# A change to a kernel

A Trainium2 kernel in raw Bass. Each change is traced through the code before it is run; then its result is given, and at the end why.

## The inputs

From the reference program:

~~~python
kernel_name = 'mk_dlrm_tower_d1_rec_r8_d1bef4'
~~~

The reference program's inputs, by name, type and shape:

~~~text
dense_ctx: float32 [2048, 16]
ids: int32 [2048, 26]
tbl_0: float32 [1250, 32]
tbl_1: float32 [1250, 32]
tbl_2: float32 [125000, 32]
tbl_3: float32 [125000, 32]
tbl_4: float32 [1000, 32]
tbl_5: float32 [1250, 32]
tbl_6: float32 [1250, 32]
tbl_7: float32 [1000, 32]
tbl_8: float32 [1250, 32]
tbl_9: float32 [1000, 32]
tbl_10: float32 [1250, 32]
tbl_11: float32 [12500, 32]
tbl_12: float32 [1250, 32]
tbl_13: float32 [12500, 32]
tbl_14: float32 [1250, 32]
tbl_15: float32 [125000, 32]
tbl_16: float32 [1250, 32]
tbl_17: float32 [1250, 32]
tbl_18: float32 [1250, 32]
tbl_19: float32 [1000, 32]
tbl_20: float32 [125000, 32]
tbl_21: float32 [12500, 32]
tbl_22: float32 [125000, 32]
tbl_23: float32 [12500, 32]
tbl_24: float32 [1000, 32]
tbl_25: float32 [1250, 32]
W_top1: float32 [272, 512]
b_top1: float32 [512]
W_top2: float32 [512, 256]
b_top2: float32 [256]
W_top3: float32 [256, 1]
L0_rec_W1: float32 [128, 26, 26]
L0_rec_b1: float32 [128]
L0_rec_W2: float32 [128, 128, 26]
L0_rec_b2: float32 [128]
~~~

## The kernel

This version passes the check below. Parts that the changes do not touch are left out, as marked.

~~~python
from contextlib import ExitStack
import concourse.bass as bass
from concourse import mybir
fp32 = mybir.dt.float32
int32 = mybir.dt.int32
bf16 = mybir.dt.bfloat16
fp32r = mybir.dt.float32r
ALU = mybir.AluOpType
ACT = mybir.ActivationFunctionType
NP = 128
B, F, K = 2048, 26, 32
H = 128
ND = 16
N1, N2 = 512, 256
TILES = B // NP
Q = NP // K
GROUPS = NP // Q
HALF = GROUPS // 2
UNIT = 2
UNITS = GROUPS // UNIT
BANK = 512
HF = F // 2
def tri(r):
    return r * (r + 1) // 2
NPAIR = tri(HF)
CONST = NPAIR
FIELD0 = 96
ROWS = FIELD0 + HF
ONE = F
TS = F + 1
LOW = 64
UPPER = CONST + 1 - LOW
SMALL = 7
TALL = 10
P28, N28 = 0, HF - 1
NU_LAST, MU_SMALL, MU_TALL = 0, 1, 1 + SMALL
P1, N1S = P28 + N28, 4
CROSS = [(0, 4), (4, 7), (7, 10), (10, 13)]
ONE_UPPER = [(1, 3), (2, 3)]
NPACK = P1 + N1S
KP = 96 + UPPER
V_ONE, V_P1 = 0, 1
V_OTHER = V_P1 + N1S
V_OWN = V_OTHER + HF
V_P28 = V_OWN + HF - SMALL
NV = V_P28 + N28
PARTS = 3
SHORTS = 10
PER_BANK = 5
PACED = 11
def short_fields(rows):
    return sorted(range(F), key=lambda f: rows[f])[:SHORTS]
def build(nc, dense_ctx, ids, short_ids, tables, W_top1, b_top1, W_top2, b_top2, W_top3, W1, b1, W2, b2, out):
    ctx = ExitStack()
    with ctx:
        def sb(name, shape, dt=fp32):
            return ctx.enter_context(nc.sbuf_tensor(name, shape, dt))
        def sem(name):
            return ctx.enter_context(nc.semaphore(name))
        SHORT = short_fields([table.shape[0] for table in tables])
        short_rows_of = [tables[f].shape[0] for f in SHORT]
        SIZES = sorted(set(short_rows_of))
        CHUNK = max(n for n in range(1, NP + 1) if all(size % n == 0 for size in SIZES))
        CHUNKS = [size // CHUNK for size in SIZES]
        OF_SIZE = [[o for o in range(SHORTS) if short_rows_of[o] == size] for size in SIZES]
        FIRST_CHUNK = [sum(rows // CHUNK for rows in short_rows_of[:o]) for o in range(SHORTS + 1)]
        ALL_CHUNKS = FIRST_CHUNK[SHORTS]
        assert all(short_rows_of[o] <= short_rows_of[o + 1] for o in range(SHORTS - 1))
        BY_CHUNK = [min(o for o in range(SHORTS) if short_rows_of[o] > c * CHUNK) for c in range(CHUNKS[-1])]
        ONEHOT_AT = [sum(SHORTS - BY_CHUNK[d] for d in range(c)) for c in range(CHUNKS[-1] + 1)]
        BY_FIELD = sorted(SHORT)
        ROW_PARTS = [BY_FIELD[j:j + PER_BANK] for j in range(0, SHORTS, PER_BANK)]
# ... lines 73 to 76 left out
        PAIRS_SIZE, PACK_SIZE = 2 * HALF * 2 * ROWS, NPACK * NP
        work = sb("work", [NP, PAIRS_SIZE + PACK_SIZE])
        pairs = work[:, 0:PAIRS_SIZE].rearrange("p (n g c x) -> p n g c x", n=2, g=HALF, c=2)
        packs = work[:, PAIRS_SIZE:PAIRS_SIZE + PACK_SIZE].rearrange("p (s b) -> p s b", s=NPACK)
        t_area = sb("t_area", [NP, 2 * 2 * TS * NP])
        tsum = t_area[:, :].rearrange("p (n s b) -> p n s b", n=2, s=2 * TS)
        v = sb("v", [NP, NV, H])
        ident = sb("ident", [NP, NP])
        top1_hi, top1_lo = (sb(f"top1_{part}", [NP, 2, N1], fp32r) for part in ("hi", "lo"))
        top1d = sb("top1d", [3 * K, N1 + N2], fp32r)
        top2_hi, top2_lo = (sb(f"top2_{part}", [NP, N1 // NP, N2], fp32r) for part in ("hi", "lo"))
        top3 = sb("top3", [NP, N2])
        b2k = sb("b2k", [NP, 1])
        denseT = sb("denseT", [3 * K, B], fp32r)
        z_hi, z_lo = (sb(f"z_{part}", [NP, 2, 2, NP], fp32r) for part in ("hi", "lo"))
        h1_hi, h1_lo = (sb(f"h1_{part}", [NP, N1], fp32r) for part in ("hi", "lo"))
# ... lines 93 to 99 left out
        first_row_int, first_row = sb("first_row_int", [NP, len(SIZES)], int32), sb("first_row", [NP, len(SIZES)])
        moved = work[:, 0:F * F * HF].rearrange("p (c x y z) -> p c x y z", c=2, x=HF, y=F)
        assert F * F * HF <= PAIRS_SIZE + PACK_SIZE
        T_SIZE = 2 * TS * NP
        cut = [0, 0]
        def part_of_tsum(n, size):
            cut[n] += size
            assert cut[n] <= T_SIZE
            return t_area[:, n * T_SIZE + cut[n] - size:n * T_SIZE + cut[n]]
        w2raw = part_of_tsum(0, H * F).rearrange("p (i m) -> p i m", m=F)
        w1raw = part_of_tsum(0, F * F).rearrange("p (r c) -> p r c", c=F)
        w2T = part_of_tsum(1, F * H).rearrange("p (m h) -> p m h", h=H)
        w1p = part_of_tsum(1, 2 * (NPAIR + 1)).rearrange("p (c x) -> p c x", c=2)
        w1s = [part_of_tsum(1, F * HF).rearrange("p (y z) -> p y z", y=F) for c in range(2)]
        top1_raw = part_of_tsum(0, 2 * N1).rearrange("p (a n) -> p a n", a=2)
        onehot_words = onehot_area[:, :].bitcast(fp32)
        chunks_of = [len(of) * chunks for of, chunks in zip(OF_SIZE, CHUNKS)]
        raw_tables = [area[0:CHUNK, 0:n * K].rearrange("p (c k) -> p c k", k=K)
                      for area, n in zip((part_of_tsum(0, chunks_of[0] * K), onehot_words), chunks_of)]
        assert len(SIZES) == 2
        extra = [onehot_words[:, 0:F * NPAIR].rearrange("p (y x) -> p y x", y=F),
                 part_of_tsum(1, F * NPAIR).rearrange("p (y x) -> p y x", y=F)]
        dense_raw = part_of_tsum(1, TILES * ND).rearrange("p (t c) -> p t c", c=ND)
        dense, dense_hi, dense_lo = (v[:, s:s + TILES * K // H, :].rearrange("p s (t c) -> p (s t) c", c=K)
                                     for s in (0, 4, 8))
        top_raw = v[0:3 * K, 12:12 + (N1 + N2) // H, :].rearrange("p s h -> p (s h)")
        assert 12 + (N1 + N2) // H <= V_OWN
        top2_raw = packs[:, 0:8, :].rearrange("p (a s) b -> p a (s b)", a=N1 // NP)
        dense_hiT, dense_loT = (embT[n][:, :, :].rearrange("p g m -> p (g m)")[:, 0:TILES * K].rearrange("p (t c) -> p t c", c=K)
                                for n in range(2))
        psum = ctx.enter_context(nc.psum_tensor("psum", [NP, 8, BANK], fp32))
        T_BANKS = 3
        z_ps, h2_ps = (psum[:, n, :] for n in (3, 6))
        h1_ps = psum[:, 4:6, :].rearrange("p c (a n b) -> p (c a) n b", n=2, b=NP)
        def rows_ps(t, part):
            return psum[:, part if isinstance(t, int) and t == 0 else 7 - part, 0:PER_BANK * PARTS * K]
        w1_in, w2_in, b1_in, b2_in = sem("w1_in"), sem("w2_in"), sem("b1_in"), sem("b2_in")
        dense_in, top_in = sem("dense_in"), sem("top_in")
        idx_in = sem("idx_in")
        gathered = [[sem(f"gathered{n}_{c}") for c in range(2)] for n in range(2)]
        short_in = sem("short_in")
        ids_in = sem("ids_in")
        rows_known = sem("rows_known")
        left_ready = sem("left_ready")
        onehot_ready = sem("onehot_ready")
        rows_full, rows_ready = sem("rows_full"), sem("rows_ready")
        ident_zero, ident_ready = sem("ident_zero"), sem("ident_ready")
        zero_ready, diag_zero = sem("zero_ready"), sem("diag_zero")
# ... lines 148 to 150 left out
        dve_own = sem("dve_own")
        sym_ready = sem("sym_ready")
        prep_full = sem("prep_full")
        prep_out = sem("prep_out")
        extra_ready = sem("extra_ready")
        consts_ready = sem("consts_ready")
        embT_ready, diag_ready = sem("embT_ready"), sem("diag_ready")
        pairs_ready = sem("pairs_ready")
        pieces_out, packs_ready = sem("pieces_out"), sem("packs_ready")
        t_full, t_out = sem("t_full"), sem("t_out")
        z_full, z_out = sem("z_full"), sem("z_out")
        h1_full, h1_out = sem("h1_full"), sem("h1_out")
        top1_in, top1_ready = sem("top1_in"), sem("top1_ready")
        top2_in, top2_ready = sem("top2_in"), sem("top2_ready")
        z_lo_ready, h1_lo_ready = sem("z_lo_ready"), sem("h1_lo_ready")
        h2_full, y_ready = sem("h2_full"), sem("y_ready")
        stored = sem("stored")
        def rows_in(i, n, c):
            return 16 * sum(f // HF == c for f in range(F) if f not in SHORT) * (i + 1)
        w2T_jobs = [range(m, min(m + 4, F)) for m in range(0, F, 4)]
        v_jobs = [([("one", c, 0, CONST + 1 - c) for c in range(2)],
                   [(c, 1, 0, LOW, LOW * c, V_ONE) for c in range(2)]
                   + [(c, 1, LOW, CONST + 1 - c, 32 * ONE_UPPER[c][0], V_P1 + ONE_UPPER[c][1]) for c in range(2)])]
        for j, (lo, hi) in enumerate(CROSS):
            v_jobs.append(([("cross", 0, nu, HF) for nu in range(lo, hi)], [(0, hi - lo, 0, HF, 32 * j, V_P1)]))
        JOBS_W1 = len(v_jobs)
        for c in range(2):
            for lo in range(0, HF, 4):
                hi = min(lo + 4, HF)
                at = (32 * 2 * c, V_P28 + lo) if lo < N28 else (32 * (2 * c + 1), V_P28 + NU_LAST)
                v_jobs.append(([("other", c, nu, CONST + 1) for nu in range(lo, hi)],
                               [(0, hi - lo, 0, LOW, LOW * c, V_OTHER + lo), (0, hi - lo, LOW, CONST + 1, *at)]))
            for lo in range(0, HF, 4):
                moves = []
                for mu in range(lo, min(lo + 4, HF)):
                    rows = tri(mu + 1)
                    if mu < SMALL:
                        moves.append((mu - lo, 1, 0, rows, 32 * (2 * c + 1), V_P28 + MU_SMALL + mu))
                        continue
# ... lines 190 to 194 left out
        AFTER_MOVED = AFTER_W2T + F
        AFTER_V0 = AFTER_MOVED + (JOBS_W1 + len(v_jobs)) // 2
        PREPS = AFTER_MOVED + len(v_jobs)
        def prep_bank(n):
            return psum[:, 4 + n % 4, :]
        block = ctx.enter_context(nc.Block())
        @block.sync
        def _(eng):
            def load_ids_all(t):
                src = short_ids[:, bass.ts(t, NP)].rearrange("(o j) b -> o j b", o=1)
                eng.dma_start(ids_all[:, :, :], src.broadcast_to([CHUNK, SHORTS, NP])).then_inc(ids_in, 16)
            eng.dma_start(idx[:, :], ids.rearrange("(p t) f -> p (t f)", p=NP)).then_inc(idx_in, 16)
            eng.dma_start(w1raw.rearrange("p r c -> p (r c)"), W1.rearrange("h r c -> h (r c)")).then_inc(w1_in, 16)
            eng.dma_start(w2raw.rearrange("p i m -> p (i m)"), W2.rearrange("h i m -> h (i m)")).then_inc(w2_in, 16)
            for size, of in enumerate(OF_SIZE):
                for j, o in enumerate(of):
                    n = CHUNKS[size]
                    eng.dma_start(raw_tables[size][:, j * n:(j + 1) * n, :].rearrange("p c k -> p (c k)"),
                                  tables[SHORT[o]].rearrange("(p c) k -> p (c k)", c=n)).then_inc(short_in, 16)
            load_ids_all(0)
            for c in range(2):
                eng.dma_start(w1p[:, c, NPAIR:NPAIR + 1], b1.rearrange("(h o) -> h o", o=1)).then_inc(b1_in, 16)
            eng.dma_start(b2k[:, :], b2.rearrange("(h o) -> h o", o=1)).then_inc(b2_in, 16)
            eng.dma_start(dense_raw.rearrange("p t c -> p (t c)"), dense_ctx.rearrange("(p t) c -> p (t c)", p=NP))\
                .then_inc(dense_in, 16)
            eng.dma_start(top1_raw, W_top1[0:2 * H, :].rearrange("(a p) n -> p a n", p=NP)).then_inc(top1_in, 16)
            eng.wait_ge(top_zero, 1)
            for at in (0, K, 2 * K):
                eng.dma_start(top_raw[at:at + ND, 0:N1], W_top1[2 * H:2 * H + ND, :]).then_inc(top_in, 16)
                eng.dma_start(top_raw[at + ND:at + ND + 1, N1:N1 + N2], b_top2.rearrange("(o n) -> o n", o=1)).then_inc(top_in, 16)
                eng.dma_start(top_raw[at + ND:at + ND + 1, 0:N1], b_top1.rearrange("(o n) -> o n", o=1)).then_inc(top_in, 16)
            eng.dma_start(top3[:, :], W_top3.rearrange("n o -> o n").broadcast_to([NP, N2])).then_inc(top_in, 16)
            eng.wait_ge(left_ready, 1)
            load_ids_all(1)
            eng.wait_ge(extra_ready, 2)
            eng.dma_start(top2_raw, W_top2.rearrange("(a p) n -> p a n", p=NP)).then_inc(top2_in, 16)
            for t in range(2, TILES):
                eng.wait_ge(left_ready, t)
                load_ids_all(t)
            eng.wait_ge(y_ready, TILES)
            eng.dma_start(out.rearrange("(p t) o -> p (t o)", p=NP), y[:, :]).then_inc(stored, 16)
            eng.wait_ge(stored, 16)
        LOADS_TOP = 10
        @block.gpsimd
        def _(eng):
            eng.memset(ident[:, :], 0.0).then_inc(ident_zero, 1)
            eng.wait_ge(ident_zero, 1)
            eng.affine_select(out=ident[:, :], in_=ident[:, :], compare_op=ALU.not_equal, fill=1.0, base=0,
                              pattern=[[-1, NP]], channel_multiplier=1).then_inc(ident_ready, 1)
            for size, n in enumerate(CHUNKS):
                eng.iota(first_row_int[:, size:size + 1], pattern=[[0, 1]], base=0, channel_multiplier=n).then_inc(rows_known, 1)
            def gather(t, paced_by, marks):
                n = t % 2
                fields = [f for f in range(F) if f not in SHORT]
                for j, f in enumerate(fields):
                    mark = marks(j)
                    if mark > 0 and (j == 0 or mark > marks(j - 1)):
                        eng.wait_ge(paced_by, mark)
                        eng.nop(nofuse=True)
                    eng.indirect_dma_start(
                        emb[n][:, f * K:(f + 1) * K], None, tables[f],
                        bass.IndirectOffsetOnAxis(ap=idx[:, t * F + f:t * F + f + 1], axis=0),
                    ).then_inc(gathered[n][f // HF], 16)
            eng.wait_ge(idx_in, 16)
            eng.nop(nofuse=True)
            gather(0, prep_full, lambda j: 0)
            gather(1, prep_full, lambda j: AFTER_W2T + HF + 2 * j)
            for t in range(2, TILES):
                eng.wait_ge(embT_ready, 2 * (t - 1))
                gather(t, t_full, lambda j, done=UNITS * (t - 2): done + 1 + min(j, PACED) * UNITS // PACED if j < PACED else 0)
        @block.vector
        def _(eng):
            own = 0
            nc.vector.memset(zero[:, :], 0.0).then_inc(zero_ready, 1)
            nc.vector.memset(top_raw[:, :], 0.0).then_inc(top_zero, 1)
            nc.vector.memset(dense, 1.0).then_inc(dve_own, 1)
            own += 1
            eng.wait_ge(w1_in, 16)
            diagonal = w1raw.rearrange("p r c -> p (r c)")[:, 0:F * F:F + 1]
            nc.vector.tensor_scalar(diagonal, diagonal, 0.5, None, ALU.mult).then_inc(dve_own, 1)
            own += 1
            eng.wait_ge(dve_own, own)
            w1t = w1raw.rearrange("p r c -> p c r")
            for c in range(2):
# ... lines 279 to 283 left out
                for r in range(HF):
                    rows, cols = HF * c + r, slice(HF * c, HF * c + r + 1)
                    last = nc.vector.tensor_tensor(w1p[:, c, tri(r):tri(r) + r + 1], w1raw[:, rows, cols],
                                                   w1t[:, rows, cols], ALU.add)
            last.then_inc(sym_ready, 1)
            eng.wait_ge(diag_zero, 1)
            for q in range(Q):
                part = slice(K * q, K * q + K)
                nc.vector.memset(diag[part, :, q, ONE], 1.0)
            def make_onehot(t):
                eng.wait_ge(ids_in, 16 * (t + 1))
                for size, of in enumerate(OF_SIZE):
                    mine = slice(of[0], of[-1] + 1)
                    last = nc.vector.tensor_scalar(ids_left[:, mine, :], ids_all[:, mine, :],
                                                   first_row[0:CHUNK, size:size + 1], None, ALU.subtract)
                last.then_inc(left_ready, 1)
                eng.wait_ge(left_ready, t + 1)
                for c in range(CHUNKS[-1]):
                    last = nc.vector.tensor_scalar(onehot[:, ONEHOT_AT[c]:ONEHOT_AT[c + 1], :], ids_left[:, BY_CHUNK[c]:SHORTS, :],
                                                   float(c), None, ALU.is_equal)
                last.then_inc(onehot_ready, 1)
            def make_rows(t, n):
                for part, fields in enumerate(ROW_PARTS):
                    eng.wait_ge(rows_full, 2 * t + part + 1)
                    of_field = rows_ps(t, part).rearrange("p (j a k) -> p j k a", a=PARTS, k=K)
                    runs = [j for j, f in enumerate(fields) if j == 0 or fields[j - 1] != f - 1] + [PER_BANK]
                    for lo, hi in zip(runs, runs[1:]):
                        last = nc.vector.tensor_reduce(
                            emb[n][:, fields[lo] * K:(fields[lo] + hi - lo) * K].rearrange("p (j k) -> p j k", k=K),
                            of_field[:, lo:hi], mybir.AxisListType.X, ALU.add)
                last.then_inc(rows_ready, 1)
            def lay_out_dense(at, src):
                dst = denseT[at:at + K, :].rearrange("p (t q g) -> p q t g", q=Q, g=GROUPS)
                for q in range(Q):
                    last = nc.vector.tensor_copy(dst[:, q], src[K * q:K * q + K, :, :])
                last.then_inc(dense_ready, 1)
# ... lines 320 to 322 left out
            for raw, of in zip(raw_tables, OF_SIZE):
                mine = slice(FIRST_CHUNK[of[0]], FIRST_CHUNK[of[-1] + 1])
                for part in range(PARTS):
                    nc.vector.tensor_copy(table_parts[:, mine, part, :], raw).then_inc(dve_own, 1)
                    own += 1
                    eng.wait_ge(dve_own, own)
                    if part + 1 < PARTS:
                        nc.vector.tensor_tensor(raw, raw, table_parts[:, mine, part, :], ALU.subtract).then_inc(dve_own, 1)
                        own += 1
                        eng.wait_ge(dve_own, own)
# ... lines 333 to 357 left out
            eng.wait_ge(b2_in, 16)
            nc.vector.tensor_scalar(b2k[:, :], b2k[:, :], float(K), None, ALU.mult).then_inc(consts_ready, 1)
            eng.wait_ge(top1_in, 16)
            nc.vector.tensor_copy(top1_hi[:, :, :], top1_raw).then_inc(dve_own, 1)
# ... lines 362 to 366 left out
            for c in range(2):
# ... lines 368 to 375 left out
                for r in range(HF):
                    at = tri(r)
                    nc.vector.memset(extra[c][:, r, at + r:at + r + 1], 0.0)
                    last = nc.vector.tensor_tensor(extra[c][:, r + 1:F, at:at + r + 1], moved[:, c, r, r + 1:F, 0:r + 1],
# ... lines 380 to 387 left out
            def split_top2():
                eng.wait_ge(top2_in, 16)
                nc.vector.tensor_copy(top2_hi[:, :, :], top2_raw).then_inc(dve_own, 1)
                eng.wait_ge(dve_own, own_top2)
                nc.vector.tensor_tensor(top2_lo[:, :, :], top2_raw, top2_hi[:, :, :].bitcast(fp32), ALU.subtract)\
                    .then_inc(top2_ready, 1)
            def zero_packs():
                eng.wait_ge(top2_ready, 1)
                nc.vector.memset(packs[:, :, :], 0.0).then_inc(dve_own, 1)
                eng.wait_ge(dve_own, own_zeros)
            def pack(t, n):
                if not (isinstance(t, int) and t < 1):
                    eng.wait_ge(z_full, t)
                eng.wait_ge(t_out, UNITS * t + UNITS)
                for c in range(2):
                    first, second = 32 * 2 * c, 32 * (2 * c + 1)
                    own_at, other_at = c * TS + c * HF, c * TS + (1 - c) * HF
                    upper = slice(LOW, LOW + UPPER)
                    nc.vector.tensor_copy(packs[first:first + UPPER, P28:P28 + N28, :],
                                          tsum[upper, n, other_at:other_at + N28, :])
                    nc.vector.tensor_copy(packs[second:second + UPPER, P28 + NU_LAST, :],
                                          tsum[upper, n, other_at + N28, :])
                    nc.vector.tensor_copy(packs[second:second + tri(SMALL), P28 + MU_SMALL:P28 + MU_SMALL + SMALL, :],
                                          tsum[0:tri(SMALL), n, own_at:own_at + SMALL, :])
                    nc.vector.tensor_copy(packs[second:second + UPPER, P28 + MU_TALL:P28 + MU_TALL + HF - TALL, :],
                                          tsum[upper, n, own_at + TALL:own_at + HF, :])
                    quadrant, slot = ONE_UPPER[c]
                    nc.vector.tensor_copy(packs[32 * quadrant:32 * quadrant + UPPER, P1 + slot, :],
                                          tsum[upper, n, c * TS + ONE, :])
                for j, (lo, hi) in enumerate(CROSS):
                    last = nc.vector.tensor_copy(packs[32 * j:32 * j + HF, P1:P1 + hi - lo, :],
                                                 tsum[FIELD0:ROWS, n, HF + lo:HF + hi, :])
                last.then_inc(pieces_out, 1)
                eng.wait_ge(pieces_out, t + 1)
                for dst, src, count in ((HF, TS, HF), (SMALL, TS + HF + SMALL, HF - SMALL), (ONE, TS + ONE, 1)):
                    last = nc.vector.tensor_copy(tsum[LOW:2 * LOW, n, dst:dst + count, :],
                                                 tsum[0:LOW, n, src:src + count, :])
                last.then_inc(packs_ready, 1)
            def z_low(t, n):
                eng.wait_ge(z_out, t + 1)
                nc.vector.tensor_tensor(z_lo[:, 0, n, :], z_ps[:, 0:NP], z_hi[:, 0, n, :].bitcast(fp32), ALU.subtract)
                nc.vector.scalar_tensor_tensor(z_lo[:, 1, n, :], z_ps[:, NP:2 * NP], b2k[:, 0:1],
                                               z_hi[:, 1, n, :].bitcast(fp32), ALU.add, ALU.subtract)\
                    .then_inc(z_lo_ready, 1)
            def h1_low(t, n):
                eng.wait_ge(h1_out, t + 1)
                nc.vector.scalar_tensor_tensor(h1_lo[:, :].rearrange("p (a b) -> p a b", b=NP), h1_ps[:, :, n, :], 0.0,
                                               h1_hi[:, :].bitcast(fp32).rearrange("p (a b) -> p a b", b=NP),
                                               ALU.max, ALU.subtract).then_inc(h1_lo_ready, 1)
            def make_y(t):
                eng.wait_ge(h2_full, t + 1)
                nc.vector.scalar_tensor_tensor(h2_ps[:, 0:N2], h2_ps[:, 0:N2], 0.0, top3[:, :], ALU.max, ALU.mult,
                                               accum_out=y[:, bass.ds(t, 1)]).then_inc(y_ready, 1)
            def tile(t, i, n):
                if not (isinstance(t, int) and t < 1):
                    make_rows(t, n)
                eng.wait_ge(rows_ready, t + 1)
                e = embT[n][:, :, :]
                halves = e.rearrange("p g (c r) -> p g c r", c=2)
                for c in range(2):
                    eng.wait_ge(gathered[n][c], rows_in(i, n, c))
                    if c == 0 and not (isinstance(t, int) and t < 2):
                        eng.wait_ge(diag_ready, 2 * t - 2)
                    nc.vector.transpose(e[:, :, c * HF:(c + 1) * HF].rearrange("p g m -> p m g"),
                                        emb[n][:, c * HF * K:(c + 1) * HF * K].rearrange("p (m k) -> p m k", k=K))\
                        .then_inc(embT_ready, 1)
                eng.wait_ge(embT_ready, 2 * t + 2)
                for half in range(2):
                    if not (isinstance(t, int) and t < 1):
                        eng.wait_ge(t_full, UNITS * t - UNITS + (UNITS // 2) * (half + 1))
                    g = slice(HALF * half, HALF * half + HALF)
                    nc.vector.tensor_copy(pairs[:, half, :, 0, FIELD0:ROWS], e[:, g, 0:HF])
                    for r in range(HF):
                        last = nc.vector.tensor_tensor(pairs[:, half, :, :, tri(r):tri(r) + r + 1], halves[:, g, :, 0:r + 1],
                                                       halves[:, g, :, r:r + 1].broadcast_to([NP, HALF, 2, r + 1]), ALU.mult)
                    last.then_inc(pairs_ready, 1)
                known = isinstance(t, int)
                if known and t == 0:
                    eng.wait_ge(prep_full, AFTER_V0)
                    make_onehot(1)
                    split_top2()
                    zero_packs()
                elif not known or t + 1 < TILES:
                    make_onehot(t + 1)
                if not known or t >= 2:
                    z_low(t - 2, n)
                if not known or t >= 4:
                    make_y(t - 4)
                if not known or t >= 1:
                    pack(t - 1, 1 - n)
                if not known or t >= 3:
                    h1_low(t - 3, 1 - n)
            for t in range(4):
                tile(t, t // 2, t % 2)
            with eng.Fori(2, TILES // 2 - 1) as i:
                for n in range(2):
                    tile(2 * i + n, i, n)
            for t in range(TILES - 2, TILES):
                tile(t, t // 2, t % 2)
            pack(TILES - 1, 1)
            make_y(TILES - 4)
            h1_low(TILES - 3, 1)
            z_low(TILES - 2, 0)
            make_y(TILES - 3)
            z_low(TILES - 1, 1)
            for t in range(TILES - 2, TILES):
                h1_low(t, t % 2)
            for t in range(TILES - 2, TILES):
                make_y(t)
        @block.scalar
        def _(eng):
            eng.wait_ge(zero_ready, 1)
            nc.scalar.copy(diag[:, :, :, :].rearrange("p g q m -> p (g q m)"),
                           zero[:, :].broadcast_to([NP, GROUPS * Q * (F + 1)])).then_inc(diag_zero, 1)
# ... lines 502 to 507 left out
            for x in range(F):
                n = AFTER_W2T + x
                eng.wait_ge(prep_full, n + 1)
                nc.scalar.copy(moved[:, x // HF, x % HF, x % HF:F, :].rearrange("p y z -> p (y z)"),
                               prep_bank(n)[:, 0:(F - x % HF) * HF]).then_inc(prep_out, 1)
            def v_out(lo, hi):
                for n in range(lo, hi):
                    eng.wait_ge(prep_full, n + 1)
                    for a, count, row, end, at, s in v_jobs[n - AFTER_MOVED][1]:
                        last = nc.scalar.copy(v[at:at + end - row, s:s + count, :],
                                              prep_bank(n)[row:end, a * H:(a + count) * H].rearrange("p (s h) -> p s h", h=H))
                    last.then_inc(prep_out, 1)
            def fill_diag(t, n, half, quadrants=range(Q)):
                eng.wait_ge(embT_ready, 2 * t + 2)
                if not (isinstance(t, int) and t < 1):
                    eng.wait_ge(t_full, UNITS * t - UNITS + (UNITS // 2) * (half + 1))
                g = slice(HALF * half, HALF * half + HALF)
                for q in quadrants:
                    part = slice(K * q, K * q + K)
                    last = nc.scalar.copy(diag[part, g, q, 0:F],
                                          embT[n][part, g, :])
                if Q - 1 in quadrants:
                    last.then_inc(diag_ready, 1)
            def unit_out(t, n, u):
                if u == 0 and isinstance(t, int) and t == 0:
                    eng.wait_ge(top1_ready, 1)
                if u == 0 and not (isinstance(t, int) and t < 2):
                    eng.wait_ge(z_full, t - 1)
                    eng.wait_ge(packs_ready, t - 1)
                eng.wait_ge(t_full, UNITS * t + u + 1)
                src = psum[0:ROWS, u % T_BANKS, :].rearrange("p (b c) -> p b c", b=UNIT)
                src = src[:, :, 0:Q * 2 * TS].rearrange("p g (q s) -> p g q s", q=Q)
                dst = tsum[0:ROWS, n].rearrange("p s (q g) -> p g q s", q=Q)[:, UNIT * u:UNIT * u + UNIT]
                nc.scalar.copy(dst, src).then_inc(t_out, 1)
            def z_move(t, i, n):
                if not (isinstance(i, int) and i < 1):
                    eng.wait_ge(h1_full, i)
                eng.wait_ge(z_full, t + 1)
                nc.scalar.copy(z_hi[:, 0, n, :], z_ps[:, 0:NP])
                nc.scalar.activation(z_hi[:, 1, n, :], z_ps[:, NP:2 * NP], ACT.Identity, bias=b2k[:, 0:1]).then_inc(z_out, 1)
            def h1_move(t, i, n):
                if not (isinstance(t, int) and t < 1):
                    eng.wait_ge(h2_full, t)
                eng.wait_ge(h1_full, i + 1)
                nc.scalar.activation(h1_hi[:, :].rearrange("p (a b) -> p a b", b=NP), h1_ps[:, :, n, :],
                                     ACT.Relu).then_inc(h1_out, 1)
            def step(t, i, n):
                known = isinstance(t, int)
                if not known or t < TILES:
                    for u in range(UNITS // 2):
                        unit_out(t, n, u)
                if not known or 3 <= t < TILES:
                    h1_move(t - 3, i - 2 + n, 1 - n)
                if not known or t < TILES:
                    for u in range(UNITS // 2, UNITS):
                        unit_out(t, n, u)
                if not known or t < TILES - 1:
                    for half in range(2):
                        fill_diag(t + 1, 1 - n, half)
                if known and t == TILES - 1:
                    h1_move(t - 2, i - 1, 1)
                if not known or t >= 1:
                    z_move(t - 1, i - 1 + n, 1 - n)
            eng.wait_ge(consts_ready, 1)
# ... lines 572 to 586 left out
        def _(eng):
            def free_bank(n):
                if n >= 4:
                    eng.wait_ge(prep_out, n - 3)
# ... lines 591 to 598 left out
            for x in range(F):
                n = AFTER_W2T + x
                eng.wait_ge(prep_out, max(n - 3, x // 4 + 1))
                nc.tensor.matmul(prep_bank(n)[:, 0:(F - x % HF) * HF], w2T[:, x, :],
                                 w1s[x // HF][:, x % HF:F, :].rearrange("p y z -> p (y z)"),
                                 start=True, stop=True).then_inc(prep_full, 1)
            def make_v():
                eng.wait_ge(b1_in, 32)
                for n, (columns, _) in enumerate(v_jobs, AFTER_MOVED):
# ... lines 608 to 612 left out
                    for a, (what, c, third, rows) in enumerate(columns):
# ... lines 614 to 618 left out
                        else:
                            y_local = third + HF * (what == "other")
                            m = HF * c + third if what == "own" else HF * (1 - c) + third
                            nc.tensor.matmul(dst, w1p[:, c, 0:rows], w2T[:, m, :], start=True, stop=False)
                            pr = min(rows, NPAIR)
                            last = nc.tensor.matmul(prep_bank(n)[0:pr, a * H:(a + 1) * H], extra[c][:, y_local, 0:pr],
                                                    ident[:, :], start=False, stop=True)
                    last.then_inc(prep_full, 1)
            def t_units(t, n, half):
                eng.wait_ge(pairs_ready, 2 * t + half + 1)
                eng.wait_ge(diag_ready, 2 * t + half + 1)
                for u in range(half * UNITS // 2, (half + 1) * UNITS // 2):
                    if not isinstance(t, int) or t + 1 < TILES:
                        for part, at in enumerate((9, 13) if isinstance(t, int) and t == 0 else (3, 9)):
                            if u == at:
                                short_rows(t + 1, part)
                    before = u - T_BANKS if u >= T_BANKS else max(w for w in range(UNITS) if w % T_BANKS == u) - UNITS
                    if not (isinstance(t, int) and UNITS * t + before < 0):
                        eng.wait_ge(t_out, UNITS * t + before + 1)
                    for j in range(UNIT):
                        g = UNIT * u + j
                        at = j * (BANK // UNIT)
                        dst = psum[0:ROWS, u % T_BANKS, at:at + Q * 2 * TS]
                        dst = dst.rearrange("p (q s) -> p q s", q=Q)
                        for c in range(2):
                            last = nc.tensor.matmul(dst[:, :, c * TS:(c + 1) * TS], pairs[:, half, g % HALF, c, :],
                                                    diag[:, g, :, :], start=True, stop=True)
                    last.then_inc(t_full, 1)
            def cin(t, n):
                moments, packed = tsum[:, n], packs
                eng.wait_ge(packs_ready, t + 1)
                if isinstance(t, int) and t == 0:
                    eng.wait_ge(prep_out, PREPS)
                else:
                    eng.wait_ge(z_lo_ready, t)
                terms = [(V_ONE, moments, ONE, 2 * LOW)] + [(V_P1 + a, packed, P1 + a, KP) for a in range(N1S)]
                for a, (s, src, slot, rows) in enumerate(terms):
                    nc.tensor.matmul(z_ps[:, 0:NP], v[0:rows, s, :], src[0:rows, slot, :],
                                     start=(a == 0), stop=(a == len(terms) - 1))
                terms = [(V_OTHER + nu, moments, HF + nu, 2 * LOW) for nu in range(HF)]
                terms += [(V_OWN + mu - SMALL, moments, mu, 2 * LOW) for mu in range(SMALL, HF)]
                terms += [(V_P28 + a, packed, P28 + a, KP) for a in range(N28)]
                for a, (s, src, slot, rows) in enumerate(terms):
                    last = nc.tensor.matmul(z_ps[:, NP:2 * NP], v[0:rows, s, :], src[0:rows, slot, :],
                                            start=(a == 0), stop=(a == len(terms) - 1))
                last.then_inc(z_full, 1)
            def short_rows(t, part):
                eng.wait_ge(onehot_ready, t + 1)
                if isinstance(t, int) and t == 1:
                    eng.wait_ge(prep_out, PREPS)
                elif not (isinstance(t, int) and t == 0):
                    eng.wait_ge(rows_ready, t)
                    if part == 1 and not (isinstance(t, int) and t < 5):
                        eng.wait_ge(y_ready, t - 4)
                for j, f in enumerate(ROW_PARTS[part]):
                    o = SHORT.index(f)
                    chunks = short_rows_of[o] // CHUNK
                    for c in range(chunks):
                        last = nc.tensor.matmul(rows_ps(t, part)[:, j * PARTS * K:(j + 1) * PARTS * K],
                                                onehot[:, ONEHOT_AT[c] + o - BY_CHUNK[c], :],
                                                table_parts[:, FIRST_CHUNK[o] + c].rearrange("p a k -> p (a k)"),
                                                start=(c == 0), stop=(c == chunks - 1))
                last.then_inc(rows_full, 1)
            def layer1(i):
                if isinstance(i, int) and i == 0:
                    eng.wait_ge(dense_ready, 3)
                    eng.wait_ge(top1_ready, 1)
                else:
                    eng.wait_ge(h1_lo_ready, 2 * i)
                eng.wait_ge(z_out, 2 * i + 2)
                for a in range(N1 // NP):
                    dst = h1_ps[:, a, :, :].rearrange("p n b -> p (n b)")
                    cols = slice(a * NP, (a + 1) * NP)
                    nc.tensor.matmul(dst, top1d[:, cols], denseT[:, bass.ts(i, 2 * NP)], start=True, stop=False)
                    for top1, z in ((top1_hi, z_hi), (top1_lo, z_hi), (top1_hi, z_lo)):
                        if a == 0 and z is z_lo:
                            eng.wait_ge(z_lo_ready, 2 * i + 2)
                        for s in range(2):
                            last = nc.tensor.matmul(dst, top1[:, s, cols], z[:, s, :, :].rearrange("p n b -> p (n b)"),
                                                    start=False, stop=(z is z_lo and s == 1))
                last.then_inc(h1_full, 1)
            def layer2(t, n):
                eng.wait_ge(h1_out, t + 1)
                if isinstance(t, int) and t == 0:
                    eng.wait_ge(top2_ready, 1)
                else:
                    eng.wait_ge(y_ready, t)
                if not (isinstance(t, int) and t + 4 >= TILES):
                    eng.wait_ge(rows_ready, t + 5)
                dst = h2_ps[:, 0:N2]
                nc.tensor.matmul(dst, denseT[:, 0:NP], top1d[:, N1:N1 + N2], start=True, stop=False)
                for h1, top2 in ((h1_hi, top2_hi), (h1_hi, top2_lo), (h1_lo, top2_hi)):
                    if h1 is h1_lo:
                        eng.wait_ge(h1_lo_ready, t + 1)
                    for s in range(N1 // NP):
                        last = nc.tensor.matmul(dst, h1[:, s * NP:(s + 1) * NP], top2[:, s, :], start=False,
                                                stop=(h1 is h1_lo and s == N1 // NP - 1))
                last.then_inc(h2_full, 1)
            def step(t, i, n):
                known = isinstance(t, int)
                if not known or t < TILES:
                    t_units(t, n, 0)
                if n == 1 and (not known or t >= 3):
                    layer1(i - 1)
                if not known or t < TILES:
                    t_units(t, n, 1)
                if not known or 3 <= t < TILES:
                    layer2(t - 3, 1 - n)
                if not known or t >= 1:
                    cin(t - 1, 1 - n)
                if known and t == TILES - 1:
                    layer2(t - 2, 1)
            for part in range(2):
                short_rows(0, part)
            eng.wait_ge(consts_ready, 1)
            eng.wait_ge(top_in, 16 * LOADS_TOP)
            make_v()
            for t in range(4):
                step(t, t // 2, t % 2)
            with eng.Fori(2, TILES // 2 - 1) as i:
                for n in range(2):
                    step(2 * i + n, i, n)
            for t in range(TILES - 2, TILES + 1):
                step(t, t // 2, t % 2)
            layer1(TILES // 2 - 1)
            for n in range(2):
                layer2(TILES - 2 + n, n)
def kernel(**inputs):
    import numpy as np
    import concourse.bacc as bacc
    from concourse.bass_utils import run_bass_kernel_spmd
    nc = bacc.Bacc("TRN2", target_bir_lowering=False, num_devices=1, dynamic_dma_scratch_size=4096)
    arrays = {}
    def dram(name):
        a = np.ascontiguousarray(inputs[name])
        arrays[f"in_{name}"] = a
        return nc.dram_tensor(f"in_{name}", a.shape, mybir.dt.from_np(a.dtype), kind="ExternalInput").ap()
    out = nc.dram_tensor("out_y", (B, 1), fp32, kind="ExternalOutput").ap()
# ... lines 757 to 762 left out
    r = run_bass_kernel_spmd(nc, [arrays], core_ids=[0])
    return r.results[0]["out_y"]
~~~

## The check

Each version is built for the chip and then run in the instruction-level simulator with its race detector on. The run must end, and the outputs must be finite and agree with the reference within bounds. A version can fail by a data race, a semaphore race, a deadlock, NaN or inf, wrong values, a read of memory that it has not written, or a refusal by the build. The simulator fills memory that was never written with NaN and refuses most reads of bytes that still belong to an earlier tile.

## Change 1, to the kernel above

~~~diff
--- before.py
+++ after.py
@@ -124,13 +124,22 @@
                                      for s in (0, 4, 8))
         top_raw = v[0:3 * K, 12:12 + (N1 + N2) // H, :].rearrange("p s h -> p (s h)")
         assert 12 + (N1 + N2) // H <= V_OWN
+        last_packs = work[:, 0:PACK_SIZE].rearrange("p (s b) -> p s b", s=NPACK)
+        assert PACK_SIZE <= PAIRS_SIZE // 2
+        last_h1_hi, last_h1_lo = (part[:, :, :, :].rearrange("p a n b -> p (a n b)") for part in (z_hi, z_lo))
         top2_raw = packs[:, 0:8, :].rearrange("p (a s) b -> p a (s b)", a=N1 // NP)
         dense_hiT, dense_loT = (embT[n][:, :, :].rearrange("p g m -> p (g m)")[:, 0:TILES * K].rearrange("p (t c) -> p t c", c=K)
                                 for n in range(2))
         psum = ctx.enter_context(nc.psum_tensor("psum", [NP, 8, BANK], fp32))
         T_BANKS = 3
-        z_ps, h2_ps = (psum[:, n, :] for n in (3, 6))
+        z_ps = psum[:, 3, :]
+        def h2_ps(t):
+            return psum[:, 7 if isinstance(t, int) and t == TILES - 1 else 6, 0:N2]
         h1_ps = psum[:, 4:6, :].rearrange("p c (a n b) -> p (c a) n b", n=2, b=NP)
+        def h1_parts(t):
+            if isinstance(t, int) and t == TILES - 1:
+                return last_h1_hi, last_h1_lo
+            return h1_hi[:, :], h1_lo[:, :]
         def rows_ps(t, part):
             return psum[:, part if isinstance(t, int) and t == 0 else 7 - part, 0:PER_BANK * PARTS * K]
         w1_in, w2_in, b1_in, b2_in = sem("w1_in"), sem("w2_in"), sem("b1_in"), sem("b2_in")
@@ -157,6 +166,7 @@
         embT_ready, diag_ready = sem("embT_ready"), sem("diag_ready")
         pairs_ready = sem("pairs_ready")
         pieces_out, packs_ready = sem("pieces_out"), sem("packs_ready")
+        last_packs_zero = sem("last_packs_zero")
         t_full, t_out = sem("t_full"), sem("t_out")
         z_full, z_out = sem("z_full"), sem("z_out")
         h1_full, h1_out = sem("h1_full"), sem("h1_out")
@@ -262,6 +272,8 @@
             for t in range(2, TILES):
                 eng.wait_ge(embT_ready, 2 * (t - 1))
                 gather(t, t_full, lambda j, done=UNITS * (t - 2): done + 1 + min(j, PACED) * UNITS // PACED if j < PACED else 0)
+            eng.wait_ge(t_full, UNITS * (TILES - 1) + UNITS // 2)
+            eng.memset(last_packs[:, :, :], 0.0).then_inc(last_packs_zero, 1)
         @block.vector
         def _(eng):
             own = 0
@@ -396,26 +408,30 @@
                 nc.vector.memset(packs[:, :, :], 0.0).then_inc(dve_own, 1)
                 eng.wait_ge(dve_own, own_zeros)
             def pack(t, n):
-                if not (isinstance(t, int) and t < 1):
+                into = packs
+                if isinstance(t, int) and t == TILES - 1:
+                    into = last_packs
+                    eng.wait_ge(last_packs_zero, 1)
+                elif not (isinstance(t, int) and t < 1):
                     eng.wait_ge(z_full, t)
                 eng.wait_ge(t_out, UNITS * t + UNITS)
                 for c in range(2):
                     first, second = 32 * 2 * c, 32 * (2 * c + 1)
                     own_at, other_at = c * TS + c * HF, c * TS + (1 - c) * HF
                     upper = slice(LOW, LOW + UPPER)
-                    nc.vector.tensor_copy(packs[first:first + UPPER, P28:P28 + N28, :],
+                    nc.vector.tensor_copy(into[first:first + UPPER, P28:P28 + N28, :],
                                           tsum[upper, n, other_at:other_at + N28, :])
-                    nc.vector.tensor_copy(packs[second:second + UPPER, P28 + NU_LAST, :],
+                    nc.vector.tensor_copy(into[second:second + UPPER, P28 + NU_LAST, :],
                                           tsum[upper, n, other_at + N28, :])
-                    nc.vector.tensor_copy(packs[second:second + tri(SMALL), P28 + MU_SMALL:P28 + MU_SMALL + SMALL, :],
+                    nc.vector.tensor_copy(into[second:second + tri(SMALL), P28 + MU_SMALL:P28 + MU_SMALL + SMALL, :],
                                           tsum[0:tri(SMALL), n, own_at:own_at + SMALL, :])
-                    nc.vector.tensor_copy(packs[second:second + UPPER, P28 + MU_TALL:P28 + MU_TALL + HF - TALL, :],
+                    nc.vector.tensor_copy(into[second:second + UPPER, P28 + MU_TALL:P28 + MU_TALL + HF - TALL, :],
                                           tsum[upper, n, own_at + TALL:own_at + HF, :])
                     quadrant, slot = ONE_UPPER[c]
-                    nc.vector.tensor_copy(packs[32 * quadrant:32 * quadrant + UPPER, P1 + slot, :],
+                    nc.vector.tensor_copy(into[32 * quadrant:32 * quadrant + UPPER, P1 + slot, :],
                                           tsum[upper, n, c * TS + ONE, :])
                 for j, (lo, hi) in enumerate(CROSS):
-                    last = nc.vector.tensor_copy(packs[32 * j:32 * j + HF, P1:P1 + hi - lo, :],
+                    last = nc.vector.tensor_copy(into[32 * j:32 * j + HF, P1:P1 + hi - lo, :],
                                                  tsum[FIELD0:ROWS, n, HF + lo:HF + hi, :])
                 last.then_inc(pieces_out, 1)
                 eng.wait_ge(pieces_out, t + 1)
@@ -430,13 +446,14 @@
                                                z_hi[:, 1, n, :].bitcast(fp32), ALU.add, ALU.subtract)\
                     .then_inc(z_lo_ready, 1)
             def h1_low(t, n):
+                hi, lo = h1_parts(t)
                 eng.wait_ge(h1_out, t + 1)
-                nc.vector.scalar_tensor_tensor(h1_lo[:, :].rearrange("p (a b) -> p a b", b=NP), h1_ps[:, :, n, :], 0.0,
-                                               h1_hi[:, :].bitcast(fp32).rearrange("p (a b) -> p a b", b=NP),
+                nc.vector.scalar_tensor_tensor(lo.rearrange("p (a b) -> p a b", b=NP), h1_ps[:, :, n, :], 0.0,
+                                               hi.bitcast(fp32).rearrange("p (a b) -> p a b", b=NP),
                                                ALU.max, ALU.subtract).then_inc(h1_lo_ready, 1)
             def make_y(t):
                 eng.wait_ge(h2_full, t + 1)
-                nc.vector.scalar_tensor_tensor(h2_ps[:, 0:N2], h2_ps[:, 0:N2], 0.0, top3[:, :], ALU.max, ALU.mult,
+                nc.vector.scalar_tensor_tensor(h2_ps(t), h2_ps(t), 0.0, top3[:, :], ALU.max, ALU.mult,
                                                accum_out=y[:, bass.ds(t, 1)]).then_inc(y_ready, 1)
             def tile(t, i, n):
                 if not (isinstance(t, int) and t < 1):
@@ -488,8 +505,8 @@
             make_y(TILES - 4)
             h1_low(TILES - 3, 1)
             z_low(TILES - 2, 0)
+            z_low(TILES - 1, 1)
             make_y(TILES - 3)
-            z_low(TILES - 1, 1)
             for t in range(TILES - 2, TILES):
                 h1_low(t, t % 2)
             for t in range(TILES - 2, TILES):
@@ -546,10 +563,13 @@
                 nc.scalar.copy(z_hi[:, 0, n, :], z_ps[:, 0:NP])
                 nc.scalar.activation(z_hi[:, 1, n, :], z_ps[:, NP:2 * NP], ACT.Identity, bias=b2k[:, 0:1]).then_inc(z_out, 1)
             def h1_move(t, i, n):
-                if not (isinstance(t, int) and t < 1):
+                hi, _ = h1_parts(t)
+                if isinstance(t, int) and t == TILES - 1:
+                    eng.wait_ge(h1_lo_ready, t)
+                elif not (isinstance(t, int) and t < 1):
                     eng.wait_ge(h2_full, t)
                 eng.wait_ge(h1_full, i + 1)
-                nc.scalar.activation(h1_hi[:, :].rearrange("p (a b) -> p a b", b=NP), h1_ps[:, :, n, :],
+                nc.scalar.activation(hi.rearrange("p (a b) -> p a b", b=NP), h1_ps[:, :, n, :],
                                      ACT.Relu).then_inc(h1_out, 1)
             def step(t, i, n):
                 known = isinstance(t, int)
@@ -645,7 +665,7 @@
                                                     diag[:, g, :, :], start=True, stop=True)
                     last.then_inc(t_full, 1)
             def cin(t, n):
-                moments, packed = tsum[:, n], packs
+                moments, packed = tsum[:, n], last_packs if isinstance(t, int) and t == TILES - 1 else packs
                 eng.wait_ge(packs_ready, t + 1)
                 if isinstance(t, int) and t == 0:
                     eng.wait_ge(prep_out, PREPS)
@@ -698,21 +718,24 @@
                                                     start=False, stop=(z is z_lo and s == 1))
                 last.then_inc(h1_full, 1)
             def layer2(t, n):
+                hi, lo = h1_parts(t)
                 eng.wait_ge(h1_out, t + 1)
                 if isinstance(t, int) and t == 0:
                     eng.wait_ge(top2_ready, 1)
+                elif isinstance(t, int) and t == TILES - 1:
+                    eng.wait_ge(rows_ready, TILES)
                 else:
                     eng.wait_ge(y_ready, t)
                 if not (isinstance(t, int) and t + 4 >= TILES):
                     eng.wait_ge(rows_ready, t + 5)
-                dst = h2_ps[:, 0:N2]
+                dst = h2_ps(t)
                 nc.tensor.matmul(dst, denseT[:, 0:NP], top1d[:, N1:N1 + N2], start=True, stop=False)
-                for h1, top2 in ((h1_hi, top2_hi), (h1_hi, top2_lo), (h1_lo, top2_hi)):
-                    if h1 is h1_lo:
+                for h1, top2 in ((hi, top2_hi), (hi, top2_lo), (lo, top2_hi)):
+                    if h1 is lo:
                         eng.wait_ge(h1_lo_ready, t + 1)
                     for s in range(N1 // NP):
                         last = nc.tensor.matmul(dst, h1[:, s * NP:(s + 1) * NP], top2[:, s, :], start=False,
-                                                stop=(h1 is h1_lo and s == N1 // NP - 1))
+                                                stop=(h1 is lo and s == N1 // NP - 1))
                 last.then_inc(h2_full, 1)
             def step(t, i, n):
                 known = isinstance(t, int)
@@ -726,8 +749,6 @@
                     layer2(t - 3, 1 - n)
                 if not known or t >= 1:
                     cin(t - 1, 1 - n)
-                if known and t == TILES - 1:
-                    layer2(t - 2, 1)
             for part in range(2):
                 short_rows(0, part)
             eng.wait_ge(consts_ready, 1)
@@ -740,6 +761,7 @@
                     step(2 * i + n, i, n)
             for t in range(TILES - 2, TILES + 1):
                 step(t, t // 2, t % 2)
+            layer2(TILES - 3, 1)
             layer1(TILES // 2 - 1)
             for n in range(2):
                 layer2(TILES - 2 + n, n)
~~~

### Trace

1. Hunks in order.
 - Aliases: `last_packs` = `work[:, 0:PACK_SIZE]`; `last_h1_hi`/`last_h1_lo` = flat views of `z_hi`/`z_lo`; `h2_ps(t)` gives bank 7 for tile 15 and bank 6 otherwise; `h1_parts(t)` picks the pair.
 - New semaphore `last_packs_zero`.
 - GpSimd: after its gathers, a wait on `t_full` and a memset of `last_packs`.
 - `pack`: tile 15 writes `last_packs` and drops its `z_full` wait.
 - `h1_low`, `make_y`: take the new operands.
 - Vector tail: `z_low(15)` now precedes `make_y(13)`.
 - `h1_move(15)`: waits on `h1_lo_ready` 15, not `h2_full` 15.
 - `cin(15)`: reads `last_packs`.
 - `layer2(15)`: waits on `rows_ready` 16, not `y_ready` 15, and writes bank 7.
 - Tensor queue: `layer2(13)` moves from the end of step 15 to after step 16, that is, after `cin(15)`.

2. Sizes. TILES=16, UNITS=16, HALF=16, ROWS=109. PAIRS_SIZE = 2*16*2*109 = 6976, so half 0 of `pairs` is columns 0..3487. NPACK=16 gives PACK_SIZE=2048, inside half 0. `z_hi` is [128,2,2,128], which is 512 columns and equals N1. Nothing new is allocated in SBUF or PSUM; the views are contiguous, and `z_hi`/`z_lo` are fp32r as `h1_hi`/`h1_lo` are.

3. Does the GpSimd memset hit `pairs` while still in use? The wait is `UNITS * (TILES - 1) + UNITS // 2` = 248. In `t_units(15, n, 0)` the units run 0..7, and unit 7 brings `t_full` to 240+8 = 248. The Trainium skill's TensorE page states that matmuls start and complete in program order, so 248 means that every matmul reading `pairs[:, 0]` is finished. Tile 15's Vector writes to half 0 come before them through `pairs_ready`. Units 8..15 read `pairs[:, 1]`, from column 3488 up, and no tile 16 refills half 0. The memset goes to SBUF, legal for GpSimd. No overlap.

4. Who writes `last_packs` before its first read? The memset covers all 128 partitions and 16 slots; `pack(15)` waits `last_packs_zero` ≥ 1 and fills its pieces. `cin(15)` is called in `step(16, 8, 0)` as `cin(15, 1)` with an integer t, so it picks `last_packs` and reads 124 rows after `packs_ready` 16. The Vector engine increments `packs_ready` behind its `pieces_out` 16 wait, so memset, copies and matmul form one chain.

5. What did the dropped `z_full` 15 wait guard? It kept `pack(15)` from overwriting `packs` under `cin(14)`. The new target is different bytes. `pack(15)` also writes `tsum[..., 1, ...]`, last read by `cin(13)`; `unit_out(15)` at u=0 waits `z_full` 14 before refilling it, and `pack(15)` waits `t_out` 256. That route covers `tsum`.

6. Queue orders at the end.
 - Tensor: `t_units(15,0)`, `layer1(6)`, `t_units(15,1)`, `layer2(12)`, `cin(14)`, `cin(15)`, `layer2(13)`, `layer1(7)`, `layer2(14)`, `layer2(15)`.
 - Vector, after tile 15: `pack(15)`, `make_y(12)`, `h1_low(13)`, `z_low(14)`, `z_low(15)`, `make_y(13)`, `h1_low(14)`, `h1_low(15)`, `make_y(14)`, `make_y(15)`.
 - Scalar, step 15 ends with `h1_move(13)`, `z_move(14)`. The lines calling its later steps are left out; the old `h1_move(14)` needed `h1_full` 8 and hence `z_out` 16, which forces `z_move(15)` before it.

7. Is there a cycle? `pack(15)` needs 248 and `t_out` 256, both due after `t_units(15,1)`. `make_y(12)` needs `h2_full` 13, from `layer2(12)`. `h1_low(13)` needs `h1_out` 14; `h1_move(13)` needs `h2_full` 13 and `h1_full` 7, both available. `z_low(14)` needs `z_out` 15, after `cin(14)`. `cin(15)` needs `z_lo_ready` 15 and `packs_ready` 16, both now given. `z_move(15)` follows with `h1_full` ≥ 7, then `z_low(15)`. `layer2(13)` needs `h1_out` 14, `y_ready` 13 and `h1_lo_ready` 14, all produced earlier. `make_y(13)` then runs. `layer1(7)` needs `h1_lo_ready` 14, `z_out` 16, `z_lo_ready` 16. None depends on something behind it.

8. The last three. `h1_move(14)` needs `h2_full` 14 and `h1_full` 8; `h1_low(14)` raises `h1_lo_ready` to 15; `h1_move(15)` then runs, and `h1_low(15)` takes it to 16. `layer2(14)` needs `y_ready` 14, given by `make_y(13)` ahead of both. `layer2(15)` needs `h1_out` 16, `rows_ready` 16 and `h1_lo_ready` 16. `make_y(14)` and `make_y(15)` wait on 15 and 16; the store waits on 16. The chain ends.

9. Does `h1_move(15)` overwrite live `z_hi`? `layer1(7)` is the last matmul reader, and `h1_full` 8 follows it. The Vector reader `z_low(15)` finished before the pass over `z_lo` in `layer1(7)`, by `z_lo_ready` 16. `h1_low(15)` writes `z_lo` after `h1_out` 16, hence also after `h1_full` 8. Both aliases are dead storage by then.

10. Could Scalar and Vector collide in banks 4 and 5? The skill's PSUM page says that even read against read of one bank and quadrant is an error. `h1_low(14)` reads both banks, and `h1_move(15)` waits `h1_lo_ready` 15, which is its completion. Then `h1_low(15)` waits `h1_out` 16. `layer1(7)` overwrites these banks only after `h1_lo_ready` 14. The replaced wait therefore carries that order.

11. Is bank 7 free for `layer2(15)`? Its steady use is `rows_ps(t, 0)`, bank 7 - 0. The last such tile is 15, read by `make_rows(15)`, which yields `rows_ready` 16: exactly the new wait. Part 1 uses bank 6, and `layer2(11)` already waited on `rows_ready` 16. `make_y(14)` works on bank 6 while `layer2(15)` writes bank 7, so the dropped `y_ready` 15 is not needed. `start=True` opens a fresh group there.

12. Moving `layer2(13)`: it reads `h1_hi`/`h1_lo` of tile 13, rewritten only by `h1_move(14)` after `h2_full` 14 and `h1_low(14)` after `h1_out` 15. Bank 6 was released by `make_y(12)`, through `y_ready` 13. For bank 3, `cin(15)` overwrites `z_ps` after `z_low(14)`, and nothing later does.

13. Python details. In `layer2`, `hi` and `lo` are bound once, so `h1 is lo` holds for the third pass alone, giving `stop` on its final matmul. Within `Fori`, t is no int, so bank 6 and the old buffers are used. Each new or reused wait counts increments made by the compute instructions of one engine, so no semaphore race appears.

14. Weighing. No fault was found. The riskiest new access is `h1_move(15)` writing `z_hi` and reading bank 5 next to `h1_low(14)`; `eng.wait_ge(h1_lo_ready, t)` with `h1_full` 8 closes it. Second is the memset over `pairs`, closed by the 248 count. The residual doubt lies in the scalar tail that is left out. The forecast is that the version passes.

Verdict before the run: it passes the check (chance of passing: 92 in 100).

### Result

The version passed the check. It also gave the right result on a Trainium2 chip.

## Why change 1 passed

A near version failed with a data race:

~~~text
PsumBankConflict: PSUM bank conflict (core 0): DVE READ(psum) and the earlier Activation READ(psum) both use PSUM bank 4, partitions 0-31, and nothing orders them: the earlier instruction is Activation instruction #523 and engine DVE is only synchronized with Activation instructions through #522.
Prior Instruction I-2987 : ACT Activation wait:S[h1_full]>=8 out=[dt.float32r@z_hi_set:[[512, 128], [1, 512]]] in=[dt.float32@psum_set+2176:[[4096, 128], [256, 4], [1, 128]], 0, 1, 0] func=ActivationFunctionType.Relu  update:S[h1_out]++1
[cut]
~~~

From that version to this one:

~~~diff
--- before.py
+++ after.py
@@ -565,5 +565,7 @@
             def h1_move(t, i, n):
                 hi, _ = h1_parts(t)
-                if not (isinstance(t, int) and (t < 1 or t == TILES - 1)):
+                if isinstance(t, int) and t == TILES - 1:
+                    eng.wait_ge(h1_lo_ready, t)
+                elif not (isinstance(t, int) and t < 1):
                     eng.wait_ge(h2_full, t)
                 eng.wait_ge(h1_full, i + 1)
~~~

The tightest place is the last `h1_move`. It reads `h1_ps[:, :, n, :]` in banks 4 and 5, and the Vector engine's `h1_low(14)` reads the same banks. The skill's PSUM page states that two engines on one bank and quadrant at once raise an error, reads against reads included.

In the earlier passing kernel, `h1_move(15)` waited for `h2_full` 15. That comes from `layer2(14)`, which itself waits for `h1_lo_ready` 15, so `h1_low(14)` was already done. Without that wait the order must come from elsewhere: `eng.wait_ge(h1_lo_ready, t)` with t = 15, raised by `h1_low(14)`.

The near version exempts tile 15 from the `h2_full` wait and puts nothing in its place. Its message shows the Activation instruction waiting for `h1_full` 8, writing `z_hi` and reading `psum` from 2176, which is 2048 + 128, so n = 1 of bank 4: this is `h1_move(15)`. The DVE reader is not named in the printed part; it is likely `h1_low(14)`, which waits only for `h1_out` 15 and so knows Activation only through the previous move. The added wait orders the pair.

`h1_low(15)` follows by `h1_out` 16. This version also gave the right result on the chip; the near version on a chip is not run.

The trace in hindsight. Step 10 decided it: it asks about read against read in banks 4 and 5 and closes it with `h1_lo_ready` 15, the very wait whose absence failed in the near version. No step that the verdict rests on is found false. Step 7 is loose where it puts both counts after `t_units(15,1)`: `t_full` reaches 248 at the end of `t_units(15,0)`, as step 3 counts, and only `t_out` 256 has to wait for `t_units(15,1)`. Recounted: 2*16*2*109 = 6976, 16*128 = 2048, 15*16 + 8 = 248, and KP = 96 + 28 = 124 all hold. Step 14 names only bank 5 for a read that covers banks 4 and 5; step 10 has both. Step 6 rests in part on the scalar tail that is left out, and infers the order of `z_move(15)` and `h1_move(14)` from the waits; the pass settles that this tail runs to its end.

To carry over. When a wait is replaced to let an engine start earlier, list what the old wait also ordered through other engines; here a wait on a matmul's completion had been keeping Scalar and Vector reads of one PSUM bank apart.
